# A change to a kernel

A Trainium2 kernel in Tile for eight cores. Each change is traced through the code before it is run; then its result is given, and at the end why.

## The inputs

From the reference program:

~~~python
kernel_name = 'mk_recurrent_d1_jaxref_r4_32292f'
~~~

The reference program's inputs, by name, type and shape, before any split over the cores:

~~~text
L0_attn_x: bfloat16 [1, 4096, 256]
L0_attn_ln_gamma: bfloat16 [256]
L0_attn_ln_beta: bfloat16 [256]
L0_attn_W_up: bfloat16 [256, 256]
L0_attn_b_up: bfloat16 [256]
L0_attn_conv_w: bfloat16 [128, 1, 3]
L0_attn_conv_b: bfloat16 [128]
L0_attn_W_delta: bfloat16 [128, 128]
L0_attn_b_delta: bfloat16 [128]
L0_attn_W_B: bfloat16 [128, 64]
L0_attn_W_C: bfloat16 [128, 64]
L0_attn_A_log: bfloat16 [128, 64]
L0_attn_D: bfloat16 [128]
L0_attn_W_down: bfloat16 [128, 256]
L0_attn_b_down: bfloat16 [256]
L0_ffn_gate: bfloat16 [256, 8]
L0_ffn_experts_w1: bfloat16 [8, 256, 1024]
L0_ffn_experts_w2: bfloat16 [8, 1024, 256]
L0_ffn_experts_w3: bfloat16 [8, 256, 1024]
~~~

## The kernel

This version passes the check below.

~~~python
import numpy as np
import ml_dtypes
from contextlib import ExitStack
from concourse import mybir, bass
F = mybir.dt.float32
B = mybir.dt.bfloat16
U32 = mybir.dt.uint32
A = mybir.ActivationFunctionType
O = mybir.AluOpType
ET = mybir.EngineType
G = [list(range(8))]
CAP = 160
NE = 8
BF = ml_dtypes.bfloat16
EPS = 1e-5
def input_shard_spec():
    return {"L0_attn_A_log": (("core_a", "core_b", "hbm"), None)}
def _consts():
    ident = np.eye(128)
    tri = (np.arange(128)[:, None] < np.arange(128)[None, :]).astype(np.float64)
    ones = np.ones((128, 128))
    sely = np.zeros((128, 8, 16))
    selb = np.zeros((64, 8, 128))
    for j in range(8):
        for dd in range(2):
            sely[dd * 64:(dd + 1) * 64, j, 2 * j + dd] = 1
            for q in range(4):
                selb[q * 16 + 2 * j + dd, j, dd * 64:(dd + 1) * 64] = 1
    iota = np.broadcast_to(np.arange(CAP), (128, CAP))
    c = np.concatenate([ident, tri, ones, sely.reshape(128, -1), iota], axis=1)
    return c.astype(BF), selb.reshape(64, -1).astype(BF)
def kernel(tc, ins, outs):
    nc = tc.nc
    x = ins["L0_attn_x"]
    cb_np, selb_np = _consts()
    cb_d = nc.inline_tensor(cb_np, name="cbf")
    selb_d = nc.inline_tensor(selb_np, name="selbd")
    slot = np.stack([np.arange(128), 128 + np.arange(128) % 32], axis=1)
    fconst = np.concatenate(
        [np.eye(128), np.broadcast_to(np.arange(8), (128, 8)), slot], axis=1
    ).astype(np.float32)
    cf_d = nc.inline_tensor(fconst, name="cf32")
    mask_np = np.ones((8, 128), np.float32)
    mask_np[0] = 0
    mask_d = nc.inline_tensor(mask_np, name="hmask")
    with ExitStack() as st:
        cp = st.enter_context(tc.sbuf_pool(name="cp", bufs=1))
        wp = st.enter_context(tc.sbuf_pool(name="wp", bufs=3))
        xp = st.enter_context(tc.sbuf_pool(name="xp", bufs=1))
        fst = ExitStack()
        st1 = ExitStack()
        tp = fst.enter_context(tc.sbuf_pool(name="tp", bufs=1))
        ps = st.enter_context(tc.psum_pool(name="ps", bufs=1))
        dp = st.enter_context(tc.tile_pool(name="dr", bufs=1, space=bass.MemoryType.DRAM))
        st.enter_context(tc.manual_schedule(engines={ET.Activation, ET.SP, ET.Pool, ET.DVE, ET.PE}))
        nc.scalar.preload_act_table_set("natural_log_exp_and_others")
        def bank2(name):
            return ps.tile([128, 2, 512], F, name=name, tag="Gp", bufs=3)
        pid = nc.sync.partition_id()
        xt = cp.tile([128, 6, 256], B, name="xt")
        nc.vector.memset(xt[:, 1, :], 0.0)
        nc.vector.memset(xt[:, 5, :], 0.0)
        xr = x[0].rearrange("(p r q) h -> r q p h", p=4, r=8, q=128)
        xq = x[0].rearrange("(t q) h -> t q h", q=128)
        xh = x[0, 7 * 128:31 * 128].rearrange("(p r q) h -> r p q h", p=3, r=8, q=128)
        nc.sync.dma_start(out=xt[:, 0, :], in_=xr[bass.ds(pid, 1), :, 0, :].rearrange("o q h -> (o q) h"))
        nc.sync.dma_start(out=xt[0:2, 1, :], in_=xq[bass.ds((pid + 31) % 32, 1), 126:128, :].rearrange("o q h -> (o q) h"))
        nc.sync.dma_start(out=xt[:, 2:5, :], in_=xr[bass.ds(pid, 1), :, 1:4, :].rearrange("o q p h -> (o q) p h"))
        for p in range(3):
            nc.sync.dma_start(out=xt[2 * p:2 * p + 2, 5, :], in_=xh[bass.ds(pid, 1), p, 126:128, :].rearrange("o q h -> (o q) h"))
        hm = cp.tile([128, 1], F, name="hm")
        nc.sync.dma_start(out=hm[:], in_=mask_d[bass.ds(pid, 1), :].rearrange("o q -> q o"))
        wup = tp.tile([128, 2, 256], B, name="wup")
        nc.scalar.dma_start(out=wup[:], in_=ins["L0_attn_W_up"].rearrange("(k p) d -> p k d", p=128))
        gam = cp.tile([128, 2], B, name="gam")
        bet = cp.tile([128, 2], B, name="bet")
        bup = cp.tile([128, 2], B, name="bup")
        nc.scalar.dma_start(out=gam[:], in_=ins["L0_attn_ln_gamma"].rearrange("(k p) -> p k", p=128))
        cf = cp.tile([128, 138], F, name="cf")
        nc.scalar.dma_start(out=cf[:], in_=cf_d[:, :])
        identf = cf[:, 0:128]
        iota8 = cf[:, 128:136]
        slotid = cf[:, 136:138]
        vec = cp.tile([128, 6], B, name="vec")
        nc.gpsimd.dma_start(out=bup[:], in_=ins["L0_attn_b_up"].rearrange("(k p) -> p k", p=128))
        nc.gpsimd.dma_start(out=bet[:], in_=ins["L0_attn_ln_beta"].rearrange("(k p) -> p k", p=128))
        nc.gpsimd.dma_start(out=vec[:, 0:3], in_=ins["L0_attn_conv_w"].rearrange("d o k -> d (o k)"))
        for i, nm in enumerate(("L0_attn_conv_b", "L0_attn_b_delta", "L0_attn_D")):
            nc.gpsimd.dma_start(out=vec[:, 3 + i:4 + i], in_=ins[nm].rearrange("(p o) -> p o", o=1))
        wdl = cp.tile([128, 128], B, name="wdl")
        nc.gpsimd.dma_start(out=wdl[:], in_=ins["L0_attn_W_delta"][:, :])
        wb2 = cp.tile([128, 2, 64], B, name="wb2")
        wc2 = cp.tile([128, 2, 64], B, name="wc2")
        nc.gpsimd.dma_start(out=wb2[:, 0, :], in_=ins["L0_attn_W_B"][:, :])
        nc.gpsimd.dma_start(out=wc2[:, 0, :], in_=ins["L0_attn_W_C"][:, :])
        selbt = cp.tile([64, 8, 128], B, name="selbt")
        nc.sync.dma_start(out=selbt[:], in_=selb_d[:, :].rearrange("p (j c) -> p j c", j=8))
        cb = cp.tile([128, 3 * 128 + 128 + CAP], B, name="cb")
        nc.sync.dma_start(out=cb[:], in_=cb_d[:, :])
        ident = cb[:, 0:128]
        tri = cb[:, 128:256]
        ones = cb[:, 256:384]
        sely = cb[:, 384:512].rearrange("p (j c) -> p j c", j=8)
        iota = cb[:, 512:512 + CAP]
        gtb = cp.tile([128, 2, 8], B, name="gtb")
        nc.sync.dma_start(out=gtb[:], in_=ins["L0_ffn_gate"].rearrange("(k p) e -> p k e", p=128))
        alog = tp.tile([8, 128], B, name="alog")
        nc.sync.dma_start(out=alog[:], in_=ins["L0_attn_A_log"].rearrange("(j dd) n -> j (dd n)", dd=2))
        w1t, w3t, w2t = {}, {}, {}
        def load_13(e):
            w1t[e] = wp.tile([128, 2, 1024], B, name="w1", tag="w1")
            w3t[e] = wp.tile([128, 2, 1024], B, name="w3", tag="w3")
            nc.sync.dma_start(out=w1t[e][:], in_=ins["L0_ffn_experts_w1"][e].rearrange("(k p) i -> p k i", p=128))
            nc.sync.dma_start(out=w3t[e][:], in_=ins["L0_ffn_experts_w3"][e].rearrange("(k p) i -> p k i", p=128))
        def load_2(e):
            w2t[e] = wp.tile([128, 8, 256], B, name="w2", tag="w2")
            nc.sync.dma_start(out=w2t[e][:], in_=ins["L0_ffn_experts_w2"][e].rearrange("(c p) h -> p c h", p=128))
        def load_w(e):
            if e < NE:
                load_13(e)
                load_2(e)
        eps = cp.tile([128, 2], F, name="eps")
        nc.vector.memset(eps[:, 0:1], EPS)
        nc.vector.memset(eps[:, 1:2], EPS * EPS)
        for h in (wb2, wc2):
            nc.gpsimd.tensor_copy(out=h[:, 1, :], in_=h[:, 0, :])
        st6 = cp.tile([128, 6, 6], F, name="st6")
        mv = cp.tile([128, 6, 2], F, name="mv")
        lnw = cp.tile([128, 6], F, name="lnw")
        rs12 = cp.tile([128, 6], F, name="rs12")
        yn = tp.tile([128, 6, 256], F, name="yn")
        def ln(s0, s1):
            for t in range(s0, s1):
                nc.vector.bn_stats(out=st6[:, t, :], in_=xt[:, t, :])
            for t in range(s0, s1):
                nc.vector.bn_aggr(out=mv[:, t, :], in_=st6[:, t, :])
        def ln_act(s0, s1):
            sl = slice(s0, s1)
            nc.scalar.activation(out=lnw[:, sl], in_=mv[:, sl, 1], func=A.Ln, bias=eps[:, 1:2], scale=1.0 + EPS)
            nc.scalar.activation(out=rs12[:, sl], in_=lnw[:, sl], func=A.Exp, scale=-0.5)
        nb12 = cp.tile([128, 6], F, name="nb12")
        nb1 = cp.tile([128, 6], F, name="nb1")
        def ln_pool(s0, s1):
            sl = slice(s0, s1)
            nc.vector.scalar_tensor_tensor(out=nb12[:, sl], in0=mv[:, sl, 0], scalar=-1.0, in1=rs12[:, sl], op0=O.mult, op1=O.mult)
            for t in range(s0, s1):
                nc.gpsimd.tensor_scalar(out=yn[:, t, :], in0=xt[:, t, :], scalar1=rs12[:, t:t + 1], scalar2=nb12[:, t:t + 1], op0=O.mult, op1=O.add)
        def ln_norm(s0, s1, eng):
            for t in range(s0, s1):
                eng.tensor_scalar(out=yn[:, t, :], in0=xt[:, t, :], scalar1=mv[:, t, 0:1], scalar2=rs12[:, t:t + 1], op0=O.subtract, op1=O.mult)
        ln(0, 1)
        ln_act(0, 1)
        ln(1, 2)
        ln_act(1, 2)
        gamf = cp.tile([128, 2], F, name="gamf")
        nc.vector.tensor_copy(out=gamf[:], in_=gam[:])
        wupg = cp.tile([128, 2, 256], B, name="wupg")
        ln_norm(0, 1, nc.vector)
        ln_norm(1, 2, nc.vector)
        for k in range(2):
            nc.vector.tensor_scalar(out=wupg[:, k, :], in0=wup[:, k, :], scalar1=gamf[:, k:k + 1], scalar2=None, op0=O.mult)
        pm = ps.tile([128, 2], F, name="pm", tag="M")
        for c in range(2):
            for k in range(2):
                nc.tensor.matmul(pm[:, c:c + 1], lhsT=wup[:, k, c * 128:(c + 1) * 128], rhs=bet[:, k:k + 1], start=k == 0, stop=k == 1)
        bias_up = cp.tile([128, 2], F, name="bias_up")
        vf = cp.tile([128, 6], F, name="vf")
        kc = cp.tile([128, 3], F, name="kc")
        def prep():
            nc.vector.tensor_tensor(out=bias_up[:], in0=pm[:], in1=bup[:], op=O.add)
            nc.vector.tensor_copy(out=vf[:], in_=vec[:])
            nc.vector.tensor_reduce(out=kc[:, 0:1], in_=vf[:, 0:3], op=O.add, axis=mybir.AxisListType.X)
            nc.vector.scalar_tensor_tensor(out=kc[:, 2:3], in0=hm[:], scalar=-1.0, in1=bias_up[:, 0:1], op0=O.add, op1=O.mult)
            nc.vector.scalar_tensor_tensor(out=kc[:, 1:2], in0=kc[:, 0:1], scalar=bias_up[:, 0:1], in1=vf[:, 3:4], op0=O.mult, op1=O.add)
        yn32 = tp.tile([128, 2, 4, 128], F, name="yn32")
        ub = cp.tile([128, 4, 128], B, name="ub")
        yb, dlt, dud, dlt_c, dud_c = {}, [], [], {}, {}
        B2 = [cp.tile([128, 8, 128], B, name=f"B2_{p}") for p in range(4)]
        C2 = [cp.tile([128, 8, 128], B, name=f"C2_{p}") for p in range(4)]
        fr = {}
        ylo = tp.tile([128, 2, 4, 128], B, name="ylo")
        def front_up(g, p0, n, slots, hs):
            y2 = [bank2("yT")[:, 0, :], ps.tile([128, 512], F, name="yT1", tag="Y")]
            yT = [y2[k][:, 0:130 * n].rearrange("p (a b) -> p a b", a=n) for k in range(2)]
            for k in range(2):
                for i, s in enumerate(slots):
                    nc.tensor.transpose(yT[k][:, i, 2:130], yn[:, s, k * 128:(k + 1) * 128], identf)
                nc.tensor.transpose(yT[k][:, :, 0:2], yn[0:2 * n, hs, k * 128:(k + 1) * 128], identf[0:2 * n, 0:2 * n])
            ynb = cp.tile([128, 2, n, 130], B, name=f"ynb{g}")
            yb[g] = ynb
            nc.vector.tensor_copy(out=ynb[:, 0], in_=yT[0])
            nc.scalar.activation(out=ynb[:, 1], in_=yT[1], func=A.Copy)
            fr[g, 5] = yT
        def front_y32(g, p0, n, ks=(0, 1)):
            yT = fr[g, 5]
            for k in ks:
                nc.scalar.activation(out=yn32[:, k, p0:p0 + n], in_=yT[k][:, :, 2:130], func=A.Copy)
        def front_lo(g, p0, n):
            nc.gpsimd.tensor_tensor(out=ylo[:, :, p0:p0 + n], in0=yn32[:, :, p0:p0 + n], in1=yb[g][:, :, :, 2:130], op=O.subtract)
        def front_conv(g, p0, n):
            ynb = yb[g]
            lp = bank2("lp")[:, 0, 0:130 * n].rearrange("p (a b) -> p a b", a=n)
            for k in range(2):
                nc.tensor.matmul(lp, lhsT=wupg[:, k, 0:128], rhs=ynb[:, k], start=k == 0, stop=k == 1)
            fr[g, 3] = lp
        def front_conv2(g, p0, n):
            lp = fr[g, 3]
            c1 = tp.tile([128, n, 128], F, name=f"c1{g}")
            fr[g, 4] = c1
            if g == 1:
                nc.scalar.activation(out=c1[:], in_=lp[:, :, 2:130], func=A.Identity, scale=vf[:, 2:3], bias=kc[:, 1:2])
        def front_conv3(g, p0, n):
            lp = fr[g, 3]
            c1 = fr[g, 4]
            if g == 0:
                nc.vector.tensor_scalar(out=c1[:], in0=lp[:, :, 2:130], scalar1=vf[:, 2:3], scalar2=kc[:, 1:2], op0=O.mult, op1=O.add)
                nc.vector.tensor_scalar(out=lp[:, 0, 0:2], in0=lp[:, 0, 0:2], scalar1=hm[:], scalar2=kc[:, 2:3], op0=O.mult, op1=O.add)
            front_conv3a(g)
            front_conv3b(g, p0, n)
        def front_conv3a(g):
            lp, c1 = fr[g, 3], fr[g, 4]
            nc.vector.scalar_tensor_tensor(out=c1[:], in0=lp[:, :, 1:129], scalar=vf[:, 1:2], in1=c1[:], op0=O.mult, op1=O.add)
        def front_conv3b(g, p0, n):
            lp, c1 = fr[g, 3], fr[g, 4]
            nc.vector.scalar_tensor_tensor(out=c1[:], in0=lp[:, :, 0:128], scalar=vf[:, 0:1], in1=c1[:], op0=O.mult, op1=O.add)
            eu = tp.tile([128, n, 128], F, name=f"eu{g}")
            nc.vector.tensor_scalar(out=eu[:], in0=c1[:], scalar1=-80.0, scalar2=None, op0=O.max)
            fr[g, 0] = (c1, eu)
        def front_eu(g, p0, n):
            c1, eu = fr[g, 0]
            nc.scalar.activation(out=eu[:], in_=eu[:], func=A.Exp, scale=-1.0)
            nc.scalar.activation(out=eu[:], in_=eu[:], func=A.Ln, bias=1.0)
            nc.scalar.activation(out=eu[:], in_=eu[:], func=A.Exp, scale=-1.0)
        def front_u(g, p0, n):
            c1, eu = fr[g, 0]
            u = ub[:, p0:p0 + n, :]
            nc.vector.tensor_tensor(out=u, in0=c1[:], in1=eu[:], op=O.mult)
        def front_delta(g, p0, n):
            u = ub[:, p0:p0 + n, :]
            z2 = bank2("zb")
            z3 = bank2("zc")
            zd, bps = (z2[:, k, 0:128 * n].rearrange("p (a b) -> p a b", a=n) for k in range(2))
            cps = z3[:, 0, 0:128 * n].rearrange("p (a b) -> p a b", a=n)
            nc.tensor.matmul(zd, lhsT=wdl[:], rhs=u, start=True, stop=True)
            nc.tensor.matmul(bps, lhsT=wb2[:].rearrange("p a b -> p (a b)"), rhs=u, start=True, stop=True)
            nc.tensor.matmul(cps, lhsT=wc2[:].rearrange("p a b -> p (a b)"), rhs=u, start=True, stop=True)
            fr[g, 2] = (zd, bps, cps)
        def front_delta2(g, p0, n):
            front_delta2a(g, p0, n)
            front_delta2b(g, p0, n)
        def front_delta2a(g, p0, n):
            u = ub[:, p0:p0 + n, :]
            zd, bps, cps = fr[g, 2]
            az = tp.tile([128, n, 128], F, name=f"az{g}")
            nc.scalar.activation(out=az[:], in_=zd, func=A.Abs, bias=vf[:, 4:5])
            nc.scalar.activation(out=az[:], in_=az[:], func=A.Exp, scale=-1.0)
            nc.scalar.activation(out=az[:], in_=az[:], func=A.Ln, bias=1.0)
            dlf = tp.tile([128, n, 128], F, name=f"dlf{g}")
            b2l = tp.tile([128, n, 128], B, name=f"b2l{g}")
            if g == 1:
                nc.scalar.activation(out=dlf[:], in_=zd, func=A.Relu, bias=vf[:, 4:5])
                nc.scalar.activation(out=b2l[:], in_=bps, func=A.Copy)
            else:
                nc.vector.tensor_scalar(out=dlf[:], in0=zd, scalar1=vf[:, 4:5], scalar2=0.0, op0=O.add, op1=O.max)
                nc.vector.tensor_copy(out=b2l[:], in_=bps)
            c2l = tp.tile([128, n, 128], B, name=f"c2l{g}")
            nc.scalar.activation(out=c2l[:], in_=cps, func=A.Copy)
            fr[g, 6] = (u, az, dlf, b2l, c2l)
        def front_delta2b(g, p0, n):
            u, az, dlf, b2l, c2l = fr[g, 6]
            nc.vector.tensor_tensor(out=dlf[:], in0=dlf[:], in1=az[:], op=O.add)
            dul = tp.tile([128, n, 128], B, name=f"dul{g}")
            nc.vector.tensor_tensor(out=dul[:], in0=dlf[:], in1=u, op=O.mult)
            hl = tp.tile([128, 2, n, 128], B, name=f"hl{g}")
            nc.vector.tensor_copy(out=hl[:, 0], in_=dlf[:])
            nc.vector.tensor_tensor(out=hl[:, 1], in0=dlf[:], in1=hl[:, 0], op=O.subtract)
            fr[g, 1] = (b2l, c2l, dul, hl)
        exd = {}
        dus = tp.tile([16, 1, 8, 128], B, name="dus")
        for g, (p0, n) in enumerate(((0, 1), (1, 3))):
            exd[g] = (cp.tile([64, n, 8, 128], B, name=f"dlt{g}"), dp.tile([16, n, 8, 128], B, name=f"dud{g}"))
            for i in range(n):
                dlt_c[p0 + i] = (exd[g][0], i)
                dud_c[p0 + i] = (exd[g][1], i)
        def ex_outs(g, p0, n):
            return ([dus[:]] if g == 0 else []) + [exd[g][0][:], exd[g][1][:]] + [B2[p][:] for p in range(p0, p0 + n)] + [C2[p][:] for p in range(p0, p0 + n)]
        def ex_send(cc, g, p0, n):
            dl_t, du_t = exd[g]
            b2l, c2l, dul, hl = fr[g, 1]
            pat = "R (S a) q c -> S a q R c"
            S = cc.sems
            i1 = 0
            ib, ic = [], []
            def bB(i):
                ib.append(cc.remote_dma_broadcast_einops(B2[p0 + i][:], b2l[:, i], remote_sem=S[2 + 2 * i], repeat="R p c -> S p R c"))
            def bC(i):
                ic.append(cc.remote_dma_broadcast_einops(C2[p0 + i][:], c2l[:, i], remote_sem=S[3 + 2 * i], repeat="R p c -> S p R c"))
            if g == 0:
                bB(0)
            for q in range(4):
                i1 += cc.remote_dma_broadcast_einops(dl_t[16 * q:16 * q + 16], hl[:, q % 2], remote_sem=S[1], rearrange=pat)
            if g == 0:
                i2 = cc.remote_dma_broadcast_einops(dus[:], dul[:], remote_sem=S[4], rearrange=pat)
            i0 = cc.remote_dma_broadcast_einops(du_t[:], dul[:], remote_sem=S[0], rearrange=pat)
            if g == 0:
                bC(0)
            else:
                for i in range(n):
                    bB(i)
                    bC(i)
            cc.wait_inc(S[0], i0, acquire=[du_t[:]])
            cc.wait_inc(S[1], i1, acquire=[dl_t[:]])
            if g == 0:
                cc.wait_inc(S[4], i2, acquire=[dus[:]])
            for i in range(n):
                cc.wait_inc(S[2 + 2 * i], ib[i], acquire=[B2[p0 + i][:]])
                cc.wait_inc(S[3 + 2 * i], ic[i], acquire=[C2[p0 + i][:]])
        lnv = cp.tile([128, 6], F, name="lnv")
        rstd1 = cp.tile([128, 6], F, name="rstd1")
        std2 = cp.tile([128, 6], F, name="std2")
        xnb = cp.tile([128, 4, 256], B, name="xnb")
        with tc.collective(replica_groups=G, shared_outs=ex_outs(0, 0, 1), sems=5) as cc:
            front_up(0, 0, 1, [0], 1)
            prep()
            ln(2, 3)
            front_conv(0, 0, 1)
            front_conv2(0, 0, 1)
            front_y32(0, 0, 1)
            front_conv3(0, 0, 1)
            front_eu(0, 0, 1)
            ln(3, 6)
            ln_act(2, 6)
            front_u(0, 0, 1)
            ln_pool(2, 6)
            front_delta(0, 0, 1)
            front_delta2(0, 0, 1)
            nc.scalar.activation(out=lnv[:], in_=mv[:, :, 1], func=A.Ln, bias=eps[:, 0:1])
            nc.scalar.activation(out=rstd1[:], in_=lnv[:], func=A.Exp, scale=-0.5)
            nc.scalar.activation(out=std2[:], in_=lnw[:], func=A.Exp, scale=0.5)
            nc.vector.scalar_tensor_tensor(out=nb1[:], in0=mv[:, :, 0], scalar=-1.0, in1=rstd1[:], op0=O.mult, op1=O.mult)
            nc.vector.tensor_tensor(out=std2[:], in0=std2[:], in1=rstd1[:], op=O.mult)
            ex_send(cc, 0, 0, 1)
        pa = ps.tile([128, 8], B, name="pa", tag="M")
        nc.tensor.transpose(pa[:, 0:8], alog[:], ident[0:8, 0:8])
        aneg = cp.tile([128, 8], F, name="aneg")
        nc.scalar.activation(out=aneg[:], in_=pa[:], func=A.Exp)
        nc.vector.tensor_scalar(out=aneg[:], in0=aneg[:], scalar1=-1.0, scalar2=None, op0=O.mult)
        last = cp.tile([128, 8], F, name="last")
        dub, dAs, ypsd, bs = {}, {}, {}, {}
        def load_du(p, q):
            du_t, i = dud_c[p]
            t = xp.tile([128, 2, 1024], B, name="dub", tag="dub", bufs=4)
            dub[p, q] = t
            for dd in range(2):
                src = du_t[:].rearrange("(j dd) q r c -> dd q j (r c)", dd=2)[dd:dd + 1, i, 2 * q:2 * q + 2, :]
                nc.sync.dma_start(out=t[64 * dd:64 * dd + 64], in_=src.broadcast_to((64, 2, 1024)))
        def ex(s):
            p, j = divmod(s, 8)
            dl_t, i = dlt_c[p]
            dA = xp.tile([128, 1024], F, name="dA", tag="dA", bufs=7)
            dAs[s] = dA
            dl = bank2("dl")
            for hh in range(2):
                nc.tensor.matmul(dl[:, hh, :], lhsT=selbt[32 * hh:32 * hh + 32, j, :], rhs=dl_t[32 * hh:32 * hh + 32, i, 4 * hh:4 * hh + 4, :],
                                 start=True, stop=True, tile_position=(32 * hh, 0))
            nc.scalar.activation(out=dA[:], in_=dl[:].rearrange("p a b -> p (a b)"), func=A.Exp, scale=aneg[:, j:j + 1])
        def bstep(s):
            p, j = divmod(s, 8)
            b = xp.tile([128, 1024], B, name="b", tag="b", bufs=4)
            bs[s] = b
            if s < 1:
                t = bank2("dup")
                for hh in range(2):
                    nc.tensor.matmul(t[:, hh, :], lhsT=selbt[0:16, j, :], rhs=dus[:, 0, 4 * hh:4 * hh + 4, :], start=True, stop=True)
                for hh in range(2):
                    nc.vector.tensor_tensor(out=b[:, 512 * hh:512 * hh + 512], in0=B2[p][:, 4 * hh:4 * hh + 4].rearrange("p a b -> p (a b)"), in1=t[:, hh, :], op=O.mult)
                return
            nc.gpsimd.tensor_tensor(out=b[:], in0=B2[p][:].rearrange("p a b -> p (a b)"), in1=dub[p, j // 2][:, j % 2, :], op=O.mult)
        hs, chs = {}, {}
        PCH = (1, 2, 4, 5, 6, 8, 10, 11, 12, 14, 16, 17, 18, 20, 22, 25, 28, 29, 30)
        def hstep(s):
            p, j = divmod(s, 8)
            h = xp.tile([128, 1024], B, name="h", tag="h", bufs=3)
            hs[s] = h
            nc.vector.tensor_tensor_scan(out=h[:], data0=dAs[s][:], data1=bs[s][:], initial=0.0 if p == 0 else last[:, j:j + 1], op0=O.mult, op1=O.add)
        def chstep(s):
            p, j = divmod(s, 8)
            h = hs[s]
            if p < 3:
                nc.scalar.activation(out=last[:, j:j + 1], in_=h[:, 1023:1024], func=A.Copy)
            ch = xp.tile([128, 1024], B, name="ch", tag="ch", bufs=3)
            chs[s] = ch
            eng = nc.gpsimd if s in PCH else nc.vector
            eng.tensor_tensor(out=ch[:], in0=C2[p][:].rearrange("p a b -> p (a b)"), in1=h[:], op=O.mult)
        def ystep(s):
            p, j = divmod(s, 8)
            if j == 0:
                t = [ps.tile([128, 512], F, name="yps", tag="M" if p % 2 else "Y", bufs=1)]
                ypsd[p] = t * 2 if p < 3 else t + [ps.tile([128, 512], F, name="yps", tag="Y", bufs=1)]
            for hh in range(2):
                nc.tensor.matmul(ypsd[p][hh][32 * hh:32 * hh + 16, :], lhsT=sely[:, j, :], rhs=chs[s][:, hh * 512:(hh + 1) * 512],
                                 start=j == 0, stop=j == 7, tile_position=(0, 32 * hh))
        nex, nb, nl = [0], [0], [0]
        ysb, yT_in = {}, {}
        def yevac(p):
            y = xp.tile([16, 8, 128], B, name="ysb", tag="ysb", bufs=1)
            for hh in range(2):
                if p == 3 and hh == 1:
                    nc.vector.tensor_copy(out=y[:, 4:8, :], in_=ypsd[p][1][32:48, :].rearrange("p (a b) -> p a b", a=4))
                    continue
                nc.scalar.activation(out=y[:, 4 * hh:4 * hh + 4, :], in_=ypsd[p][hh][32 * hh:32 * hh + 16, :].rearrange("p (a b) -> p a b", a=4), func=A.Copy)
            ysb[p] = y
        def LD(k=1):
            for _ in range(k):
                if nl[0] < 16:
                    load_du(nl[0] // 4, nl[0] % 4)
                    nl[0] += 1
        def E(k=1):
            for _ in range(k):
                if nex[0] < 32:
                    ex(nex[0])
                    nex[0] += 1
        def bpre(k):
            while nb[0] < min(32, k):
                bstep(nb[0])
                nb[0] += 1
        pend = []
        def slot(s, nE=0, units=(), pe=(), mid=(), b=3):
            if s % 2 == 1 and s > 2:
                LD()
            bpre(s + b)
            if s < 32:
                hstep(s)
            while pend:
                unit_hid(*pend.pop(0))
            for u in units:
                unit_mm(*u)
                pend.append(u)
            E(nE)
            if 11 <= s < 27 and s % 8 == 3:
                yevac(s // 8 - 1)
            if 0 <= s - 3 < 32:
                ystep(s - 3)
            for f in pe:
                f()
            if 0 <= s - 1 < 32:
                chstep(s - 1)
            if 11 <= s < 27 and s % 8 == 3:
                send_y(s // 8 - 1)
            for f in mid:
                f()
        def send_y(p):
            yr = cp.tile([128, 128], B, name=f"yr{p}")
            with tc.collective(replica_groups=G, shared_outs=[yr[:]], sems=1) as cc:
                i = cc.remote_dma_broadcast_einops(yr[:], ysb[p][:], remote_sem=cc.sems[0], rearrange="R a S c -> S (R a) c")
                cc.wait_inc(cc.sems[0], i, acquire=[yr[:]])
            yT_in[p] = yr
        load_w(0)
        LD(4)
        load_w(1)
        load_w(2)
        TS = [0, 2, 3, 4]
        cc1 = st1.enter_context(tc.collective(replica_groups=G, shared_outs=ex_outs(1, 1, 3), sems=8))
        front_up(1, 1, 3, [2, 3, 4], 5)
        front_y32(1, 1, 3, (0,))
        front_conv(1, 1, 3)
        front_conv2(1, 1, 3)
        front_conv3a(1)
        bpre(1)
        E(1)
        front_y32(1, 1, 3, (1,))
        E(1)
        for p in range(4):
            t = TS[p]
            nc.gpsimd.tensor_scalar(out=xnb[:, p, :], in0=xt[:, t, :], scalar1=rstd1[:, t:t + 1], scalar2=nb1[:, t:t + 1], op0=O.mult, op1=O.add)
        front_lo(0, 0, 1)
        bpre(2)
        front_lo(1, 1, 3)
        slot(0, 0, b=2)
        front_conv3b(1, 1, 3)
        front_eu(1, 1, 3)
        E(1)
        slot(1, 0, b=2)
        front_u(1, 1, 3)
        lg = ps.tile([128, 4, 8], F, name="lg", tag="M")
        for p in range(4):
            for k in range(2):
                hi = yb[0][:, k, 0, 2:130] if p == 0 else yb[1][:, k, p - 1, 2:130]
                nc.tensor.matmul(lg[:, p, :], lhsT=hi, rhs=gtb[:, k, :], start=k == 0, stop=False)
                nc.tensor.matmul(lg[:, p, :], lhsT=ylo[:, k, p, :], rhs=gtb[:, k, :], start=False, stop=k == 1)
        front_delta(1, 1, 3)
        L = lg
        m8 = cp.tile([128, 4, 8], F, name="m8")
        ix = cp.tile([128, 4, 8], U32, name="ix")
        for p in range(4):
            nc.vector.max(out=m8[:, p, :], in_=L[:, p, :])
            nc.vector.max_index(out=ix[:, p, :], in_max=m8[:, p, :], in_values=L[:, p, :])
        ixf = cp.tile([128, 4, 2], F, name="ixf")
        nc.vector.tensor_copy(out=ixf[:], in_=ix[:, :, 0:2])
        oh = [cp.tile([128, 4, 8], F, name=f"oh{i}") for i in range(2)]
        i8b = iota8.unsqueeze(1).broadcast_to((128, 4, 8))
        for i in range(2):
            nc.vector.tensor_tensor(out=oh[i][:], in0=i8b, in1=ixf[:, :, i:i + 1].broadcast_to((128, 4, 8)), op=O.is_equal)
        sel = cp.tile([128, 4, 8], B, name="sel")
        nc.vector.tensor_tensor(out=sel[:], in0=oh[0][:], in1=oh[1][:], op=O.add)
        dm = cp.tile([128, 4], F, name="dm")
        nc.vector.tensor_tensor(out=dm[:], in0=m8[:, :, 1], in1=m8[:, :, 0], op=O.subtract)
        nc.vector.tensor_tensor(out=dm[:, 0:1], in0=dm[:, 0:1], in1=std2[:, 0:1], op=O.mult)
        nc.vector.tensor_tensor(out=dm[:, 1:4], in0=dm[:, 1:4], in1=std2[:, 2:5], op=O.mult)
        w12 = cp.tile([128, 2, 4], F, name="w12")
        e2 = cp.tile([128, 4], F, name="e2")
        nc.scalar.activation(out=e2[:], in_=dm[:], func=A.Exp)
        pp = ps.tile([128, 5, 8], F, name="pp", tag="M")
        for p in range(4):
            for p2 in range(p + 1):
                nc.tensor.matmul(pp[:, p, :], lhsT=tri if p2 == p else ones, rhs=sel[:, p2, :], start=p2 == 0, stop=p2 == p)
        for p in range(4):
            nc.tensor.matmul(pp[:, 4, :], lhsT=ones, rhs=sel[:, p, :], start=p == 0, stop=p == 3)
        front_delta2a(1, 1, 3)
        slot(2, 0, b=3)
        E(1)
        front_delta2b(1, 1, 3)
        bpre(7)
        ex_send(cc1, 1, 1, 3)
        st1.close()
        nc.vector.tensor_scalar(out=w12[:, 0, :], in0=e2[:], scalar1=1.0, scalar2=None, op0=O.add)
        nc.vector.reciprocal(out=w12[:, 0, :], in_=w12[:, 0, :])
        nc.vector.tensor_tensor(out=w12[:, 1, :], in0=e2[:], in1=w12[:, 0, :], op=O.mult)
        for i in range(2):
            nc.vector.tensor_tensor(out=oh[i][:], in0=oh[i][:], in1=w12[:, i, :].unsqueeze(2).broadcast_to((128, 4, 8)), op=O.mult)
        tokw = cp.tile([128, 4, 8], F, name="tokw")
        nc.vector.tensor_tensor(out=tokw[:], in0=oh[0][:], in1=oh[1][:], op=O.add)
        pos = cp.tile([128, 4, 8], F, name="pos")
        nc.vector.scalar_tensor_tensor(out=pos[:], in0=pp[:, 0:4], scalar=1.0, in1=sel[:], op0=O.add, op1=O.mult)
        nc.vector.tensor_scalar(out=pos[:], in0=pos[:], scalar1=-1.0, scalar2=None, op0=O.add)
        cnt = cp.tile([1, 9], mybir.dt.int32, name="cnt")
        nc.vector.tensor_copy(out=cnt[:, 0:8], in_=pp[0:1, 4, :])
        nc.vector.tensor_reduce(out=cnt[:, 8:9], in_=pp[0:1, 4, :], op=O.max, axis=mybir.AxisListType.X)
        slot(3, 2)
        tokwb = cp.tile([128, 4, 8], B, name="tokwb")
        nc.vector.tensor_copy(out=tokwb[:], in_=tokw[:])
        posd = dp.tile([32, 128], B, name="posd")
        ptp = ps.tile([32, 128], F, name="ptp", tag="M")
        nc.tensor.transpose(ptp[:], pos[:].rearrange("p a b -> p (a b)"), identf)
        ptb = cp.tile([32, 128], B, name="ptb")
        nc.vector.tensor_copy(out=ptb[:], in_=ptp[:])
        sr = cp.tile([128, 4, 128], B, name="sr")
        us = cp.tile([128, 4, 128], B, name="us")
        def right():
            rp = bank2("rp")[:, 0, :].rearrange("p (a b) -> p a b", a=4)
            for g, (a, b) in enumerate(((0, 1), (1, 4))):
                for k in range(2):
                    nc.tensor.matmul(rp[:, a:b, :], lhsT=wupg[:, k, 128:256], rhs=yb[g][:, k, :, 2:130], start=k == 0, stop=k == 1)
            nc.scalar.activation(out=sr[:], in_=rp, func=A.Silu, bias=bias_up[:, 1:2])
        def mkus():
            nc.vector.scalar_tensor_tensor(out=us[:], in0=ub[:], scalar=vf[:, 5:6], in1=sr[:], op0=O.mult, op1=O.mult)
        fst.close()
        sp = st.enter_context(tc.sbuf_pool(name="sp", bufs=1, reuse_waits="tile"))
        PT = sp.tile([128, NE, 2, 4, 128], B, name="PT")
        eo = sp.tile([128, NE, 2, 256], B, name="eo")
        wsf = cp.tile([128, NE, 2], F, name="wsf")
        xg, hid = {}, {}
        UN = [(0, 1, 2), (3, 4, 5), (6, 7)]
        Pd = {}
        def mkP(e):
            P = sp.tile([128, 4, CAP], B, name="P", tag="P", bufs=2)
            for p in range(4):
                nc.vector.tensor_scalar(out=P[:, p, :], in0=iota, scalar1=pos[:, p, e:e + 1], scalar2=None, op0=O.is_equal)
            Pd[e] = P
        def gather(e):
            P = Pd[e]
            xgw = bank2("xgp")[:, 0, :]
            xgp = xgw[:, 0:2 * CAP].rearrange("p (a b) -> p a b", a=2)
            wsp = xgw[:, 2 * CAP:2 * CAP + 2]
            for hk in range(2):
                for p in range(4):
                    nc.tensor.matmul(xgp[:, hk, :], lhsT=xnb[:, p, hk * 128:(hk + 1) * 128], rhs=P[:, p, :], start=p == 0, stop=p == 3)
            xg[e] = sp.tile([128, 2, CAP], B, name="xg", tag="xg", bufs=2)
            for p in range(4):
                nc.tensor.matmul(wsp[:, 0:1], lhsT=P[:, p, 0:128], rhs=tokwb[:, p, e:e + 1], start=p == 0, stop=p == 3)
            for p in range(4):
                for c in range(4):
                    nc.tensor.matmul(wsp[32 * c:32 * c + 32, 1:2], lhsT=P[:, p, 128:160], rhs=tokwb[:, p, e:e + 1], start=p == 0, stop=p == 3, tile_position=(0, 32 * c))
            nc.scalar.activation(out=xg[e][:], in_=xgp, func=A.Copy)
            nc.scalar.activation(out=wsf[:, e, :], in_=wsp, func=A.Copy)
            hid[e] = sp.tile([128, 8, CAP], B, name="hid", tag="hid", bufs=2)
        upd = {}
        ACTU = {(e, i) for e in range(NE) for i in range(3)}
        def unit_mm(e, i):
            ics = UN[i]
            n = len(ics)
            gu = bank2("gu")
            gp, up = (gu[:, k, 0:3 * CAP].rearrange("p (a b) -> p a b", a=3) for k in range(2))
            for dst, w in ((gp, w1t[e]), (up, w3t[e])):
                for a, ic in enumerate(ics):
                    for k in range(2):
                        nc.tensor.matmul(dst[:, a, :], lhsT=w[:, k, ic * 128:(ic + 1) * 128], rhs=xg[e][:, k, :], start=k == 0, stop=k == 1)
            sg = sp.tile([128, 3, CAP], B, name="sg", tag="sg", bufs=5)
            nc.scalar.activation(out=sg[:, 0:n], in_=gp[:, 0:n], func=A.Silu)
            if (e, i) in ACTU:
                uc = sp.tile([128, 3, CAP], B, name="uc", tag="uc", bufs=5)
                nc.scalar.activation(out=uc[:, 0:n], in_=up[:, 0:n], func=A.Copy)
                up = uc
            upd[e, i] = (sg, up)
        def unit_hid(e, i):
            ics = UN[i]
            n = len(ics)
            sg, up = upd.pop((e, i))
            nc.vector.tensor_tensor(out=hid[e][:, ics[0]:ics[0] + n, :], in0=sg[:, 0:n], in1=up[:, 0:n], op=O.mult)
        def down(e):
            ep = bank2("ep")
            for ic in range(8):
                nc.tensor.matmul(ep[:, 0, 0:256], lhsT=hid[e][:, ic, 0:128], rhs=w2t[e][:, ic, :], start=ic == 0, stop=ic == 7)
            for h in range(2):
                for c in range(4):
                    nc.tensor.matmul(ep[32 * c:32 * c + 32, 1, 0:256], lhsT=hid[e][:, 4 * h + c, 128:160], rhs=w2t[e][:, 4 * h + c, :], start=h == 0, stop=h == 1, tile_position=(0, 32 * c))
            for b in range(2):
                nc.scalar.activation(out=eo[:, e, b, :], in_=ep[:, b, 0:256], func=A.Copy, scale=wsf[:, e, b:b + 1])
        def mkPT(e):
            for b in range(2):
                nc.vector.tensor_scalar(out=PT[:, e, b], in0=posB[:, :, e, :], scalar1=slotid[:, b:b + 1], scalar2=None, op0=O.is_equal)
        gb = sp.tile([128, 4, 256], B, name="gb")
        def mkzero():
            nc.gpsimd.memset(ffx[:], 0.0)
        fpt = []
        def combine(*es):
            def run():
                if not fpt:
                    fpt.append(bank2("fp"))
                    for a in range(2):
                        nc.tensor.matmul(fpt[0][:, a, :], lhsT=ident, rhs=ffx[:, 2 * a:2 * a + 2, :].rearrange("p a b -> p (a b)"), start=True, stop=False)
                fp = fpt[0][:].rearrange("p a (b c) -> p (a b) c", b=2)
                for e in es:
                    for p in range(4):
                        for b in range(2):
                            nc.tensor.matmul(fp[:, p, :], lhsT=PT[:, e, b, p, :], rhs=eo[:, e, b, :], start=False, stop=False)
            return run
        def combine_end():
            fp = fpt[0][:].rearrange("p a (b c) -> p (a b) c", b=2)
            for a in range(2):
                nc.tensor.matmul(fpt[0][:, a, :], lhsT=ident, rhs=ffx[:, 2 * a:2 * a + 2, :].rearrange("p a b -> p (a b)"), start=False, stop=True)
            nc.scalar.activation(out=gb[:], in_=fp, func=A.Silu)
        ov = []
        def overflow(e, c):
            posk = sp.tile([128, 4], F, name="posk")
            nc.vector.tensor_scalar(out=posk[:], in0=pos[:, :, e], scalar1=-float(CAP + 128 * c), scalar2=None, op0=O.add)
            P = sp.tile([128, 4, CAP], B, name="P", tag="P", bufs=2)
            for p in range(4):
                nc.vector.tensor_scalar(out=P[:, p, 0:128], in0=iota[:, 0:128], scalar1=posk[:, p:p + 1], scalar2=None, op0=O.is_equal)
            w1 = wp.tile([128, 2, 1024], B, name="w1", tag="w1")
            w3 = wp.tile([128, 2, 1024], B, name="w3", tag="w3")
            w2 = wp.tile([128, 8, 256], B, name="w2", tag="w2")
            nc.sync.dma_start(out=w1[:], in_=ins["L0_ffn_experts_w1"][e].rearrange("(k p) i -> p k i", p=128))
            nc.sync.dma_start(out=w3[:], in_=ins["L0_ffn_experts_w3"][e].rearrange("(k p) i -> p k i", p=128))
            nc.sync.dma_start(out=w2[:], in_=ins["L0_ffn_experts_w2"][e].rearrange("(c p) h -> p c h", p=128))
            t = ov[0]
            for hk in range(2):
                for p in range(4):
                    nc.tensor.matmul(t[:, 0, 128 * hk:128 * hk + 128], lhsT=xnb[:, p, hk * 128:(hk + 1) * 128], rhs=P[:, p, 0:128], start=p == 0, stop=p == 3)
            for p in range(4):
                nc.tensor.matmul(t[:, 0, 256:257], lhsT=P[:, p, 0:128], rhs=tokwb[:, p, e:e + 1], start=p == 0, stop=p == 3)
            for p in range(4):
                nc.tensor.matmul(t[:, 1, 128 * p:128 * p + 128], lhsT=P[:, p, 0:128], rhs=ident, start=True, stop=True)
            xo = sp.tile([128, 2, CAP], B, name="xg", tag="xg", bufs=2)
            wso = sp.tile([128, 1], F, name="wso")
            nc.scalar.activation(out=xo[:, :, 0:128], in_=t[:, 0, 0:256].rearrange("p (a b) -> p a b", a=2), func=A.Copy)
            nc.scalar.activation(out=wso[:], in_=t[:, 0, 256:257], func=A.Copy)
            po = sp.tile([128, 4, CAP], B, name="P", tag="P", bufs=2)
            nc.scalar.activation(out=po[:, :, 0:128], in_=t[:, 1, :].rearrange("p (a b) -> p a b", a=4), func=A.Copy)
            ho = sp.tile([128, 8, CAP], B, name="hid", tag="hid", bufs=2)
            for ics in UN:
                n = len(ics)
                gu = ov[1]
                for k2, w in enumerate((w1, w3)):
                    for a, ic in enumerate(ics):
                        for k in range(2):
                            nc.tensor.matmul(gu[:, k2, 128 * a:128 * a + 128], lhsT=w[:, k, ic * 128:(ic + 1) * 128], rhs=xo[:, k, 0:128], start=k == 0, stop=k == 1)
                sg = sp.tile([128, 3, CAP], B, name="sg", tag="sg", bufs=5)
                g3 = gu[:, :, 0:128 * n].rearrange("p k (a b) -> p k a b", a=n)
                nc.scalar.activation(out=sg[:, 0:n, 0:128], in_=g3[:, 0], func=A.Silu)
                nc.vector.tensor_tensor(out=ho[:, ics[0]:ics[0] + n, 0:128], in0=sg[:, 0:n, 0:128], in1=g3[:, 1], op=O.mult)
            ep = ov[0]
            for ic in range(8):
                nc.tensor.matmul(ep[:, 0, 0:256], lhsT=ho[:, ic, 0:128], rhs=w2[:, ic, :], start=ic == 0, stop=ic == 7)
            eoo = sp.tile([128, 256], B, name="eoo")
            nc.scalar.activation(out=eoo[:], in_=ep[:, 0, 0:256], func=A.Copy, scale=wso[:])
            cm = ov[1][:].rearrange("p a (b c) -> p (a b) c", b=2)
            for p in range(4):
                nc.tensor.matmul(cm[:, p, :], lhsT=po[:, p, 0:128], rhs=eoo[:], start=True, stop=True)
            nc.vector.tensor_tensor(out=ffx[:], in0=ffx[:], in1=cm, op=O.add)
        def overflows():
            ov.extend([bank2("ov0"), bank2("ov1")])
            with tc.If(nmax > CAP):
                for e in range(NE):
                    ne = nc.values_load(cnt[0:1, e:e + 1], min_val=0, max_val=512)
                    for c in range(3):
                        with tc.If(ne > CAP + 128 * c):
                            overflow(e, c)
        fin = {}
        def final_a(ps_):
            n = len(ps_)
            op = bank2("op")[:].rearrange("p a (b c) -> p (a b) c", b=2)
            fin[ps_] = op
            gts = []
            for p in ps_:
                gt = sp.tile([128, 128], B, name=f"gt{p}")
                nc.vector.tensor_tensor(out=gt[:], in0=yT_in[p][:], in1=sr[:, p], op=O.mult)
                gts.append(gt)
            for i, p in enumerate(ps_):
                nc.tensor.matmul(op[:, i, :], lhsT=us[:, p], rhs=wdn[:], start=True, stop=False)
                nc.tensor.matmul(op[:, i, :], lhsT=ident, rhs=xnb[:, p, :], start=False, stop=False)
                nc.tensor.matmul(op[:, i, :], lhsT=ones[0:1, :], rhs=bdn[:], start=False, stop=False)
                nc.tensor.matmul(op[:, i, :], lhsT=gts[i][:], rhs=wdn[:], start=False, stop=True)
        def final_b(ps_, parts, cc, sems):
            n = len(ps_)
            of = sp.tile([128, n, 256], F, name=f"of{ps_[0]}")
            ob = sp.tile([128, n, 256], B, name=f"ob{ps_[0]}")
            nc.vector.tensor_tensor(out=of[:], in0=fin[ps_][:, 0:n], in1=gb[:, ps_[0]:ps_[0] + n, :], op=O.mult)
            for i, p in enumerate(ps_):
                nc.vector.tensor_tensor(out=ob[:, i], in0=of[:, i], in1=xt[:, TS[p], :], op=O.add)
            incs = []
            for (i, p, a, b), sem in zip(parts, sems):
                incs.append(cc.remote_dma_broadcast_einops(evs[p][a:b], ob[a:b, i], remote_sem=sem, repeat="R p c -> S p R c"))
            for (i, p, a, b), sem, inc in zip(parts, sems, incs):
                cc.wait_inc(sem, inc, acquire=[evs[p][a:b]])
        def store(p, a=0, b=128):
            nc.sync.dma_start(out=outs[0][0].rearrange("(p r q) h -> p q r h", p=4, r=8)[p, a:b], in_=evs[p][a:b])
        wdn = cp.tile([128, 256], B, name="wdn")
        nc.sync.dma_start(out=wdn[:], in_=ins["L0_attn_W_down"][:, :])
        bdn = cp.tile([1, 256], B, name="bdn")
        nc.sync.dma_start(out=bdn[:], in_=ins["L0_attn_b_down"].rearrange("(o h) -> o h", o=1))
        def W(s0, e0, first=(), mid=()):
            slot(s0, 0, ((e0, 0), (e0, 1), (e0, 2)), pe=first, mid=mid)
            if e0 + 3 < NE:
                load_13(e0 + 3)
            slot(s0 + 1, 0, ((e0 + 1, 0), (e0 + 1, 1), (e0 + 1, 2)))
            if e0 + 4 < NE:
                load_13(e0 + 4)
        def dn(e):
            def run():
                down(e)
                if e + 3 < NE:
                    load_2(e + 3)
            return run
        def ga(e):
            return lambda: gather(e)
        def mp(*es):
            return lambda: [mkP(e) for e in es if e < NE]
        def pt(*es):
            return lambda: [mkPT(e) for e in es]
        ffx = sp.tile([128, 4, 256], B, name="ffx")
        posB = sp.tile([128, 4, 8, 128], B, name="posB")
        def ldpos():
            nc.scalar.dma_start(out=posd[:], in_=ptb[:])
            nc.sync.dma_start(out=posB[:], in_=posd[:].rearrange("(o p e) c -> o p e c", o=1, p=4).broadcast_to((128, 4, 8, 128)))
        nmax = nc.values_load(cnt[0:1, 8:9], min_val=0, max_val=512)
        mkP(0)
        mkP(1)
        slot(4, 3, pe=(ga(0), ga(1)))
        W(5, 0, (right,))
        slot(7, 2, pe=(dn(0), ldpos), mid=(mp(2), mkus))
        slot(8, 1, pe=(dn(1), ga(2)), mid=(mp(3),))
        slot(9, 2, pe=(ga(3),))
        W(10, 2)
        slot(12, 2, pe=(dn(2),), mid=(mp(4),))
        slot(13, 1, pe=(dn(3), ga(4)), mid=(mp(5), pt(0)))
        slot(14, 2, pe=(ga(5),), mid=(pt(1),))
        W(15, 4)
        slot(17, 2, pe=(dn(4),), mid=(mp(6),))
        slot(18, 1, pe=(dn(5), ga(6)), mid=(mp(7), pt(2)))
        slot(19, 2, pe=(ga(7),), mid=(pt(3),))
        W(20, 6, (), (mkzero,))
        slot(22, 2, pe=(dn(6), combine(0, 1)), mid=(pt(4), pt(5)))
        slot(23, 2, pe=(dn(7), combine(2, 3),), mid=(pt(6),))
        slot(24, 2, pe=(combine(4, 5),), mid=(pt(7),))
        overflows()
        slot(25, 2, pe=(combine(6, 7),))
        evs = [wp.tile([128, 8, 256], B, name="w2", tag="w2") for _ in range(3)] + [wp.tile([128, 8, 256], B, name="w1", tag="w1")]
        yl = [cp.tile([128, 128], B, name=f"yr{p}") for p in (2, 3)]
        def a2a(p, cc, sem):
            i = cc.remote_dma_broadcast_einops(yl[p - 2][:], ysb[p][:], remote_sem=sem, rearrange="R a S c -> S (R a) c")
            cc.wait_inc(sem, i, acquire=[yl[p - 2][:]])
            yT_in[p] = yl[p - 2]
        with tc.collective(replica_groups=G, shared_outs=[t[:] for t in yl + evs], sems=7) as cc:
            S = cc.sems
            slot(26, 2, pe=(combine_end,))
            slot(27, 2, pe=(lambda: yevac(2), lambda: a2a(2, cc, S[0])), mid=(lambda: final_a((0, 1)),))
            slot(28, mid=(lambda: final_b((0, 1), ((0, 0, 0, 128), (1, 1, 0, 128)), cc, S[1:3]),))
            store(0)
            store(1)
            slot(29, mid=(lambda: final_a((2,)),))
            slot(30, mid=(lambda: final_b((2,), ((0, 2, 0, 128),), cc, S[3:4]),))
            store(2)
            for t in range(31, 35):
                slot(t)
            yevac(3)
            a2a(3, cc, S[4])
            final_a((3,))
            final_b((3,), ((0, 3, 0, 64), (0, 3, 64, 128)), cc, S[5:7])
            store(3, 0, 64)
            store(3, 64, 128)
~~~

## The check

Each version is built for the chip and then run in the instruction-level simulator with its race detector on. The run must end, and the outputs must be finite and agree with the reference within bounds. A version can fail by a data race, a semaphore race, a deadlock, NaN or inf, wrong values, a read of memory that it has not written, or a refusal by the build. The simulator fills memory that was never written with NaN and refuses most reads of bytes that still belong to an earlier tile. Tile gives a tile its slot at its first write; tiles of one tag take their slots in the order in which the code first writes them, while other ready work may be reordered; a deadlock over slots is found when the kernel is built.

## Change 1, to the kernel above

~~~diff
--- before.py
+++ after.py
@@ -772,8 +772,8 @@
         W(20, 6, (), (mkzero,))
         slot(22, 2, pe=(dn(6), combine(0, 1)), mid=(pt(4), pt(5)))
         slot(23, 2, pe=(dn(7), combine(2, 3),), mid=(pt(6),))
+        overflows()
         slot(24, 2, pe=(combine(4, 5),), mid=(pt(7),))
-        overflows()
         slot(25, 2, pe=(combine(6, 7),))
         evs = [wp.tile([128, 8, 256], B, name="w2", tag="w2") for _ in range(3)] + [wp.tile([128, 8, 256], B, name="w1", tag="w1")]
         yl = [cp.tile([128, 128], B, name=f"yr{p}") for p in (2, 3)]
@@ -784,11 +784,11 @@
         with tc.collective(replica_groups=G, shared_outs=[t[:] for t in yl + evs], sems=7) as cc:
             S = cc.sems
             slot(26, 2, pe=(combine_end,))
-            slot(27, 2, pe=(lambda: yevac(2), lambda: a2a(2, cc, S[0])), mid=(lambda: final_a((0, 1)),))
-            slot(28, mid=(lambda: final_b((0, 1), ((0, 0, 0, 128), (1, 1, 0, 128)), cc, S[1:3]),))
+            slot(27, 2, pe=(lambda: yevac(2), lambda: a2a(2, cc, S[0])))
+            slot(28, mid=(lambda: final_a((0, 1)),))
+            slot(29, mid=(lambda: final_b((0, 1), ((0, 0, 0, 128), (1, 1, 0, 128)), cc, S[1:3]), lambda: final_a((2,))))
             store(0)
             store(1)
-            slot(29, mid=(lambda: final_a((2,)),))
             slot(30, mid=(lambda: final_b((2,), ((0, 2, 0, 128),), cc, S[3:4]),))
             store(2)
             for t in range(31, 35):
~~~

### Trace

1. The diff by hunk.
 - Hunk 1 moves `overflows()` from after `slot(24, ...)` to before it. It touches Gp tiles ov0/ov1, tags w1/w2/w3/P/xg/hid/sg, and `ffx`.
 - Hunk 2a takes `final_a((0, 1))` out of slot 27's `mid` and puts it in slot 28. It touches one Gp tile (2 banks), gt0 and gt1.
 - Hunk 2b moves `final_b((0, 1), ..., S[1:3])` from slot 28 to slot 29, followed there by `final_a((2,))`; both stores now follow slot 29. It touches evs[0], evs[1], of0, ob0, a second Gp tile and gt2.

2. Overflow and PSUM space. Gp has 3 slots of 2 banks, 6 banks in all; M and Y take the other two. Does ov0 + ov1 + fp deadlock? fp is first written in slot 22 by `combine(0, 1)` and lives to the Silu in `combine_end`. The two remaining slots rotate through dl in slot 23 and ep from `dn(7)`, each read out by ACT work issued before the `If`. ov0 and ov1 therefore obtain both. Slot 24's dl tiles then wait for ov0/ov1, whose last accesses lie inside the finished block. No access to ov0/ov1 stands after slot 24's PE work, so the cycle is absent.

3. E counts across the move. The E calls reach 4 before slot 3, 6 after it, 9 after slot 4, 24 after slot 19, 26 after 22, 28 after 23, 30 after 24 and 32 after 25. At the new `If`, dA for steps 24 to 27 is ahead of the scans; 7 buffers hold them. The 28th and 29th are written after the block, and their slots depend on earlier scans only.

4. Are the shared SBUF tags free at the earlier place? Units for e=6 and e=7 are issued in slots 20 and 21. `pend` is emptied in slot 22 by `unit_hid`, and `down(7)` runs in slot 23. So w1/w3, xg, sg, hid and w2 have all had their last ordinary reader issued before the new position. P of expert 7 was made in slot 18 and gathered in 19. Each tag can be given to overflow tiles.

5. `ffx` values. `mkzero` runs in slot 20's mid. `combine(0, 1)` in slot 22 opens both banks with ident times ffx, which is zero there. Overflow adds into `ffx`; `combine_end` in slot 26 adds ident times ffx once. Does combine(4,5) falling after the block alter the sum? It passes `start=False` and adds PT times eo only; overflow writes neither eo nor PT, nor fp's banks. The Trainium skill's PSUM page says a `first_mm` clears only its own bank, and ov0/ov1 have other banks. The value is unchanged.

6. PT for expert 7 is made in slot 24's mid, after slot 24's combine(4,5); its reader is combine(6,7) in slot 25. PT(4), PT(5) were written in slot 22. The readers follow the writers.

7. Final stage for p=0,1. `final_a((0, 1))` in slot 28 reads yT_in[0] and yT_in[1], set by `send_y` in slots 11 and 19, and sr, us, wdn, bdn from long before. Its Gp tile op: no E remains after 32, and fp is released after slot 26's Silu. `fin[(0, 1)]` is set in slot 28, before `final_b` reads it in slot 29. No KeyError.

8. `final_a((2,))` reads yT_in[2], assigned in slot 27's `a2a(2, ...)`, after `cc.wait_inc(S[0], i, acquire=[yl[0]])`. Its op takes another of three Gp slots while op(0,1) is still read by DVE. gt2, of2 and ob2 have names of their own.

9. Slot 27 itself: `ystep(24)` opens p=3's M and Y tiles before `yevac(2)` is issued. PE waits for ACT's read of the old Y tile; that read needs only ystep(23), from slot 26. Taking final_a off slot 27 removes work behind that point and adds no dependency to it.

10. Semaphores. S[0], S[1], S[2], S[3], S[4], S[5], S[6] keep one transfer each, in that order. Can a delayed wait close a cross-core cycle? The S[1]/S[2] sends precede their waits and need only ob0, hence gb, op and xt. Slot 29's chstep(28) on Pool precedes the send; chstep(29) and (30) follow and feed only p=3. All cores run the same order, so every core reaches its sends.

11. Stores. `store(0)` and `store(1)` follow final_b's acquires of evs[0] and evs[1]; `store(2)` follows slot 30. evs occupy w2/w1 slots whose last users, overflow's included, precede.

12. Weighing: the riskiest new access is slot 24's dl taking an ov slot after the conditional; it closes because all ov uses end within `overflows()`. No fault is found, and a pass is forecast, with residual doubt over the builder's handling of tiles across `tc.If`.

Verdict before the run: it passes the check (chance of passing: 90 in 100).

### Result

The version passed the check.

## Why change 1 passed

A near version deadlocked:

~~~text
concourse.bass_interp.DeadlockException: Deadlock detected!
Tile w2_1837 (needed by I-1812, BassTileConditionalBlock from kernel.py::693) is waiting for a slot of tag 'w2' (without tag= or offset=, a tile's tag is its name) of pool 'wp' (bufs=3); only 1 of that tag's slots is held (by w2_1478), but this control-flow block can't start until as many are free as its body uses.
If the tiles on a line above must be live at the same time, raise bufs= for their tag or give some of them another tag.
Core 0, ins I-4158, InstDMACopy from kernel.py::356 deadlocked waiting for instruction I-1812, BassTileConditionalBlock from kernel.py::693 to start in instruction I-4158
[cut]
~~~

From that version to this one:

~~~diff
--- before.py
+++ after.py
@@ -772,6 +772,6 @@
         W(20, 6, (), (mkzero,))
         slot(22, 2, pe=(dn(6), combine(0, 1)), mid=(pt(4), pt(5)))
+        slot(23, 2, pe=(dn(7), combine(2, 3),), mid=(pt(6),))
         overflows()
-        slot(23, 2, pe=(dn(7), combine(2, 3),), mid=(pt(6),))
         slot(24, 2, pe=(combine(4, 5),), mid=(pt(7),))
         slot(25, 2, pe=(combine(6, 7),))
~~~

The move was fragile at tag `w2`, where `wp` has `bufs=3`. Each `overflow(e, c)` allocates a `w2` tile, with 8 × 3 = 24 instances in the body, so the body uses all three slots. The rule comes from the message: a control-flow block "can't start until as many are free as its body uses". One ordinary `w2` tile whose reader comes after the block is therefore enough to stop it.

In the passing version `slot(23, 2, pe=(dn(7), combine(2, 3),), mid=(pt(6),))` stands before `overflows()`. `down(7)` is the last reader of `w2t[7]`, and with it every expert's ordinary `w2` tile has been used: expert 6 in slot 22, expert 5 in slot 18. Three of the four `evs` tiles also take `w2`, and they come later.

The near version put slot 23 after `overflows()`. The message reports one held slot, `w2_1478`. By elimination that tile is `w2t[7]`, loaded by `dn(4)` in slot 17: of the `w2` tiles written before the block, only its reader was still to come. Two slots were free where three were needed. The block I-1812 waited for `down(7)`, which was placed behind it, and the DMA I-4158 waited for I-1812. The build finds this cycle, so there was no program to run.

The trace in hindsight. The forecast was right. Step 4 decided it: it places `down(7)` in slot 23, before the new position, so the last ordinary reader of `w2` is already issued. It does not state that the block must find all three slots free at its start; that rule is only in the message. The recounted E totals (4, 6, 9, 24, 26, 28, 30, 32) and the slots for `mp(7)`, `ga(7)` and `send_y` agree with the code. Step 12 ranked the PSUM slot taken by `dl` as the riskiest point, while the near run shows that `w2` was a tight place. The pass settles the doubt in step 12 about tiles across `tc.If` for this placement only; a chip run is not run.

To carry over. When a conditional block that allocates from a rotating tag is moved earlier, count the slots its body uses and, where it uses all of the tag's slots, check that every earlier tile of that tag has its last reader before the block, since one held tile can then stop the block from starting.
